# FFN phase: slot plan with empty places for the closing blocks, and synchronisation of the routing steps

A Trainium2 kernel in raw Bass, reviewed for correctness before it was run.

## The reference

~~~python
import numpy as np
import jax
import jax.numpy as jnp
def _softmax(x, axis=-1):
    return jax.nn.softmax(x, axis=axis)
def _gelu(x):
    return jax.nn.gelu(x, approximate=True)
def _silu(x):
    return jax.nn.silu(x)
def _sigmoid(x):
    return jax.nn.sigmoid(x)
def _layernorm(x, axis=-1, eps=1e-05):
    m = jnp.mean(x, axis=axis, keepdims=True)
    v = jnp.var(x, axis=axis, keepdims=True)
    return (x - m) / jnp.sqrt(v + eps)
def _scatter_add(tgt, idx, src, axis=0):
    return tgt.at[idx].add(src)
def _segment_sum(src, seg, n):
    return jax.ops.segment_sum(src, seg, n)
kernel_name = 'mk_sandwich_d1_jaxref_r8_e15035'
def setup_inputs(seed: int=0):
    np.random.seed(seed)
    _w = jnp.asarray
    def _L0_attn_setup():
        import jax, jax.numpy as jnp
        import numpy as np
        B, T, D = (4, 256, 128)
        NUM_HEADS, HEAD_DIM = (16, 64)
        ROPE_THETA = 10000.0
        def precompute_freqs_cis(dim, max_seq_len, theta=10000.0):
            inv_freq = 1.0 / theta ** (jnp.arange(0, dim, 2, dtype=jnp.float32) / dim)
            freqs = jnp.outer(jnp.arange(max_seq_len, dtype=jnp.float32), inv_freq)
            return (jnp.cos(freqs), jnp.sin(freqs))
        def apply_rotary_emb(x, cos, sin):
            c = cos[None, None, :, :]
            s = sin[None, None, :, :]
            x1, x2 = jnp.split(x.astype(jnp.float32), 2, axis=-1)
            return jnp.concatenate([x1 * c - x2 * s, x1 * s + x2 * c], axis=-1).astype(x.dtype)
        key = jax.random.key(seed)
        ks = jax.random.split(key, 5)
        scale = 1.0 / np.sqrt(D)
        return {'x': jax.random.normal(ks[0], (B, T, D), dtype=jnp.float32), 'wq': jax.random.normal(ks[1], (NUM_HEADS * HEAD_DIM, D), dtype=jnp.float32) * scale, 'wk': jax.random.normal(ks[2], (NUM_HEADS * HEAD_DIM, D), dtype=jnp.float32) * scale, 'wv': jax.random.normal(ks[3], (NUM_HEADS * HEAD_DIM, D), dtype=jnp.float32) * scale, 'wo': jax.random.normal(ks[4], (D, NUM_HEADS * HEAD_DIM), dtype=jnp.float32) * scale}
    _L0_attn_in = _L0_attn_setup()
    def _L0_ffn_setup():
        import jax, jax.numpy as jnp
        import numpy as np
        B, S, D = (2, 256, 128)
        E, K, H = (8, 4, 128)
        SH = 2 * H
        def _silu(x):
            return x * jax.nn.sigmoid(x)
        def _swiglu(x, w1, b1, w2, b2):
            return _silu(x @ w1 + b1) * (x @ w2 + b2)
        def _moe(x, gate_w, exp_w1, exp_w3, exp_w2, sh_w1, sh_w3, sh_w2):
            b, s, d = x.shape
            t = b * s
            xt = x.reshape(t, d)
            scores = jax.nn.softmax(xt @ gate_w.T, axis=-1)
            topv, topi = jax.lax.top_k(scores, K)
            topv = topv / jnp.sum(topv, axis=-1, keepdims=True)
            combine = jnp.zeros((t, E), xt.dtype).at[jnp.arange(t)[:, None], topi].set(topv)
            g = _silu(jnp.einsum('td,edh->eth', xt, exp_w1))
            u = jnp.einsum('td,edh->eth', xt, exp_w3)
            yexp = jnp.einsum('eth,ehd->etd', g * u, exp_w2)
            routed = jnp.einsum('te,etd->td', combine, yexp)
            shared = _silu(xt @ sh_w1) * (xt @ sh_w3) @ sh_w2
            return (routed + shared).reshape(b, s, d)
        key = jax.random.key(seed)
        ks = jax.random.split(key, 24)
        f = lambda k, shape: jax.random.normal(k, shape, dtype=jnp.float32) * 0.02
        return {'x': jax.random.normal(ks[0], (B, S, D), dtype=jnp.float32), 'lin0_w': f(ks[1], (D, D)), 'lin0_b': f(ks[2], (D,)), 'swi1_w1': f(ks[3], (D, D)), 'swi1_b1': f(ks[4], (D,)), 'swi1_w2': f(ks[5], (D, D)), 'swi1_b2': f(ks[6], (D,)), 'gate_w': f(ks[7], (E, D)), 'exp_w1': f(ks[8], (E, D, H)), 'exp_w3': f(ks[9], (E, D, H)), 'exp_w2': f(ks[10], (E, H, D)), 'sh_w1': f(ks[11], (D, SH)), 'sh_w3': f(ks[12], (D, SH)), 'sh_w2': f(ks[13], (SH, D)), 'lin1_w': f(ks[14], (D, D)), 'lin1_b': f(ks[15], (D,)), 'swi2_w1': f(ks[16], (D, D)), 'swi2_b1': f(ks[17], (D,)), 'swi2_w2': f(ks[18], (D, D)), 'swi2_b2': f(ks[19], (D,))}
    _L0_ffn_in = _L0_ffn_setup()
    _d = {'L0_attn_x': _L0_attn_in['x'], 'L0_attn_wq': _L0_attn_in['wq'], 'L0_attn_wk': _L0_attn_in['wk'], 'L0_attn_wv': _L0_attn_in['wv'], 'L0_attn_wo': _L0_attn_in['wo'], 'L0_ffn_lin0_w': _L0_ffn_in['lin0_w'], 'L0_ffn_lin0_b': _L0_ffn_in['lin0_b'], 'L0_ffn_swi1_w1': _L0_ffn_in['swi1_w1'], 'L0_ffn_swi1_b1': _L0_ffn_in['swi1_b1'], 'L0_ffn_swi1_w2': _L0_ffn_in['swi1_w2'], 'L0_ffn_swi1_b2': _L0_ffn_in['swi1_b2'], 'L0_ffn_gate_w': _L0_ffn_in['gate_w'], 'L0_ffn_exp_w1': _L0_ffn_in['exp_w1'], 'L0_ffn_exp_w3': _L0_ffn_in['exp_w3'], 'L0_ffn_exp_w2': _L0_ffn_in['exp_w2'], 'L0_ffn_sh_w1': _L0_ffn_in['sh_w1'], 'L0_ffn_sh_w3': _L0_ffn_in['sh_w3'], 'L0_ffn_sh_w2': _L0_ffn_in['sh_w2'], 'L0_ffn_lin1_w': _L0_ffn_in['lin1_w'], 'L0_ffn_lin1_b': _L0_ffn_in['lin1_b'], 'L0_ffn_swi2_w1': _L0_ffn_in['swi2_w1'], 'L0_ffn_swi2_b1': _L0_ffn_in['swi2_b1'], 'L0_ffn_swi2_w2': _L0_ffn_in['swi2_w2'], 'L0_ffn_swi2_b2': _L0_ffn_in['swi2_b2']}
    _x0 = _d['L0_attn_x']
    _d['L0_attn_x'] = jax.random.normal(jax.random.fold_in(jax.random.key(seed), 1), (4, 1024, 128), dtype=_x0.dtype)
    del _x0
    return _d
def reference(L0_attn_x, L0_attn_wq, L0_attn_wk, L0_attn_wv, L0_attn_wo, L0_ffn_lin0_w, L0_ffn_lin0_b, L0_ffn_swi1_w1, L0_ffn_swi1_b1, L0_ffn_swi1_w2, L0_ffn_swi1_b2, L0_ffn_gate_w, L0_ffn_exp_w1, L0_ffn_exp_w3, L0_ffn_exp_w2, L0_ffn_sh_w1, L0_ffn_sh_w3, L0_ffn_sh_w2, L0_ffn_lin1_w, L0_ffn_lin1_b, L0_ffn_swi2_w1, L0_ffn_swi2_b1, L0_ffn_swi2_w2, L0_ffn_swi2_b2):
    def _L0_attn_ref(x, wq, wk, wv, wo):
        import jax, jax.numpy as jnp
        import numpy as np
        B, T, D = (4, 256, 128)
        NUM_HEADS, HEAD_DIM = (16, 64)
        ROPE_THETA = 10000.0
        def precompute_freqs_cis(dim, max_seq_len, theta=10000.0):
            inv_freq = 1.0 / theta ** (jnp.arange(0, dim, 2, dtype=jnp.float32) / dim)
            freqs = jnp.outer(jnp.arange(max_seq_len, dtype=jnp.float32), inv_freq)
            return (jnp.cos(freqs), jnp.sin(freqs))
        def apply_rotary_emb(x, cos, sin):
            c = cos[None, None, :, :]
            s = sin[None, None, :, :]
            x1, x2 = jnp.split(x.astype(jnp.float32), 2, axis=-1)
            return jnp.concatenate([x1 * c - x2 * s, x1 * s + x2 * c], axis=-1).astype(x.dtype)
        batch, seq_len, _ = x.shape
        q = jnp.einsum('btd,od->bto', x, wq, preferred_element_type=jnp.float32)
        k = jnp.einsum('btd,od->bto', x, wk, preferred_element_type=jnp.float32)
        v = jnp.einsum('btd,od->bto', x, wv, preferred_element_type=jnp.float32)
        q = q.reshape(batch, seq_len, NUM_HEADS, HEAD_DIM).transpose(0, 2, 1, 3)
        k = k.reshape(batch, seq_len, NUM_HEADS, HEAD_DIM).transpose(0, 2, 1, 3)
        v = v.reshape(batch, seq_len, NUM_HEADS, HEAD_DIM).transpose(0, 2, 1, 3)
        cos, sin = precompute_freqs_cis(HEAD_DIM, seq_len, ROPE_THETA)
        q = apply_rotary_emb(q, cos, sin)
        k = apply_rotary_emb(k, cos, sin)
        scale = jnp.asarray(HEAD_DIM ** (-0.5), dtype=jnp.float32)
        scores = jnp.einsum('bhid,bhjd->bhij', q, k, preferred_element_type=jnp.float32) * scale
        causal = jnp.tril(jnp.ones((seq_len, seq_len), dtype=bool))
        scores = jnp.where(causal, scores, -jnp.inf)
        probs = jax.nn.softmax(scores, axis=-1).astype(x.dtype)
        out = jnp.einsum('bhij,bhjd->bhid', probs, v, preferred_element_type=jnp.float32).astype(x.dtype)
        out = out.transpose(0, 2, 1, 3).reshape(batch, seq_len, NUM_HEADS * HEAD_DIM)
        out = jnp.einsum('btd,od->bto', out, wo, preferred_element_type=jnp.float32)
        return out
    def _L0_ffn_ref(x, lin0_w, lin0_b, swi1_w1, swi1_b1, swi1_w2, swi1_b2, gate_w, exp_w1, exp_w3, exp_w2, sh_w1, sh_w3, sh_w2, lin1_w, lin1_b, swi2_w1, swi2_b1, swi2_w2, swi2_b2):
        import jax, jax.numpy as jnp
        import numpy as np
        B, S, D = (2, 256, 128)
        E, K, H = (8, 4, 128)
        SH = 2 * H
        def _silu(x):
            return x * jax.nn.sigmoid(x)
        def _swiglu(x, w1, b1, w2, b2):
            return _silu(x @ w1 + b1) * (x @ w2 + b2)
        def _moe(x, gate_w, exp_w1, exp_w3, exp_w2, sh_w1, sh_w3, sh_w2):
            b, s, d = x.shape
            t = b * s
            xt = x.reshape(t, d)
            scores = jax.nn.softmax(xt @ gate_w.T, axis=-1)
            topv, topi = jax.lax.top_k(scores, K)
            topv = topv / jnp.sum(topv, axis=-1, keepdims=True)
            combine = jnp.zeros((t, E), xt.dtype).at[jnp.arange(t)[:, None], topi].set(topv)
            g = _silu(jnp.einsum('td,edh->eth', xt, exp_w1))
            u = jnp.einsum('td,edh->eth', xt, exp_w3)
            yexp = jnp.einsum('eth,ehd->etd', g * u, exp_w2)
            routed = jnp.einsum('te,etd->td', combine, yexp)
            shared = _silu(xt @ sh_w1) * (xt @ sh_w3) @ sh_w2
            return (routed + shared).reshape(b, s, d)
        h = x @ lin0_w + lin0_b
        h = _swiglu(h, swi1_w1, swi1_b1, swi1_w2, swi1_b2)
        h = _moe(h, gate_w, exp_w1, exp_w3, exp_w2, sh_w1, sh_w3, sh_w2)
        h = h @ lin1_w + lin1_b
        h = _swiglu(h, swi2_w1, swi2_b1, swi2_w2, swi2_b2)
        return h
    x = L0_attn_x
    x = x + _layernorm(_L0_attn_ref(_layernorm(x, axis=-1), L0_attn_wq, L0_attn_wk, L0_attn_wv, L0_attn_wo), axis=-1)
    x = x + _layernorm(_L0_ffn_ref(_layernorm(x, axis=-1), L0_ffn_lin0_w, L0_ffn_lin0_b, L0_ffn_swi1_w1, L0_ffn_swi1_b1, L0_ffn_swi1_w2, L0_ffn_swi1_b2, L0_ffn_gate_w, L0_ffn_exp_w1, L0_ffn_exp_w3, L0_ffn_exp_w2, L0_ffn_sh_w1, L0_ffn_sh_w3, L0_ffn_sh_w2, L0_ffn_lin1_w, L0_ffn_lin1_b, L0_ffn_swi2_w1, L0_ffn_swi2_b1, L0_ffn_swi2_w2, L0_ffn_swi2_b2), axis=-1)
    return x
_drawn_inputs = setup_inputs
def setup_inputs(seed=0):
    import zlib
    import numpy as np
    out = dict(_drawn_inputs(seed))
    spreads = {}
    factors = {'L0_ffn_lin0_w': 8.0,
     'L0_ffn_lin0_b': 8.0,
     'L0_ffn_swi1_w1': 8.0,
     'L0_ffn_swi1_b1': 8.0,
     'L0_ffn_swi1_w2': 8.0,
     'L0_ffn_swi1_b2': 8.0,
     'L0_ffn_gate_w': 8.0,
     'L0_ffn_exp_w1': 8.0,
     'L0_ffn_exp_w3': 8.0,
     'L0_ffn_exp_w2': 8.0,
     'L0_ffn_sh_w1': 8.0,
     'L0_ffn_sh_w3': 8.0,
     'L0_ffn_sh_w2': 8.0,
     'L0_ffn_lin1_w': 8.0,
     'L0_ffn_lin1_b': 3.895,
     'L0_ffn_swi2_w1': 5.809,
     'L0_ffn_swi2_w2': 5.51}
    for name, (base, spread) in spreads.items():
        noise = np.random.default_rng([zlib.crc32(name.encode()), seed]).standard_normal(out[name].shape)
        drawn = base * np.exp(spread * noise) if base else spread * noise
        out[name] = jnp.asarray(drawn.astype(out[name].dtype))
    for name, factor in factors.items():
        out[name] = (out[name] * factor).astype(out[name].dtype)
    return out
~~~

## The kernel before

This version failed with a data race:

~~~text
RaceCondition: Single-core race (core 0)
READ(logit) without proper synchronization with prior op WRITE(logit) which is DVE instruction #1698, but this READ is only synchronized with DVE instructions through #1689.
Prior Instruction I-26971 : DVE TensorCopy wait:S[z_ready]>=8 out=[dt.float32@logit_set+96:[[256, 128], [1, 32]]] in=[dt.float32@psZ_set+512:[[1024, 128], [1, 32]]]  update:S[logit_out]++1
Current Instruction I-26978 : DVE TensorReduce out=[dt.float32@small_set:[[64, 128], [1, 16]]] in=[dt.float32@logit_set:[[256, 128], [8, 16], [1, 8]]] op=AluOpType.max axis=AxisListType.X  update:S[route_step]++1
~~~

Parts that the change does not touch are left out, as marked.

~~~python
from contextlib import ExitStack
import numpy as np
import concourse.bass as bass
from concourse import mybir
F32 = mybir.dt.float32
F16 = mybir.dt.float16
BF16 = mybir.dt.bfloat16
ALU = mybir.AluOpType
ACT = mybir.ActivationFunctionType
AX = mybir.AxisListType
P = 128
B, T, D = 4, 1024, 128
HEADS, HD = 16, 64
HALF = HD // 2
GH = P // HALF
GROUPS = HEADS // GH
TT = T // P
NT = B * TT
CH = GH * HD // P
BANK = 512
SCALE = float(HD) ** -0.5
EPS = 1e-5
NEG = -1.0e30
LOWEST = -3.0e38
MSCALE = 64.0
VW = 2 * HD + 2
E, TOPK, H = 8, 4, 128
SH = 2 * H
NC = SH // H
KB = 4
UNITS = [(j, max(j * P, half * BANK), (half + 1) * BANK - max(j * P, half * BANK))
         for half in range(T // BANK) for j in range((half + 1) * BANK // P)]
NU = len(UNITS)
SU = NU * GH
HALVES = T // BANK
HALF_END = {max(i for i, (j, c, w) in enumerate(UNITS) if c // BANK == half): half for half in range(HALVES)}
MAXB = [[(2, 0, 3), (0, 0, 1)], [(6, 4, 3), (4, 4, 1)], [(1, 0, 2), (5, 4, 2)],
        [(3, 0, 4)], [(4, 0, 4)], [(5, 0, 4)], [(6, 0, 4)], [(7, 0, 4)], [(7, 4, 4)]]
NMIX = 3
assert sorted((t, j + i) for bank in MAXB for t, j, n in bank for i in range(n)) == [
    (t, j) for t in range(TT) for j in range(t + 1)]
LO_LAG = 0
LAG = 5
NP_ = 6
NS = 3
ROPE_LAG = 6
SUM_LAG = 2
REST_LAG = 6
LAST = B * GROUPS - 1
QK_STEPS = (0, 2, 8, 11, 18, 18, 26, 28)
V_STEPS = (4, 20, 26, 46)
LN_STEPS = (23, 30)
MX_FIRST, MX_LAST, JOIN_STEP, MT_STEP = 8, 39, 40, 43
TR1_STEPS, WO_STEPS, TR0_STEPS = (11, 15), (19, 21), (32, 36)
QK_EARLY = ((2, 3, 4, 5, 6, 7, 8, 9), (0, 1, 2, 3, 10, 12, 17, 19))
V_EARLY, MX_EARLY = (4, 5, 23, 27), 7
EARLY_STEPS = 12
X_STATS, X_RECIPROCAL, X_NORMAL = 6, 9, 26
Y_STATS, Y_JOIN, Y_ROOT, Y_INVERSE, Y_ADD = 2, 26, 29, 33, 34
Z_JOIN, Z_ROOT, Z_INVERSE, Z_TURN = 12, 17, 20, 23
LO_DVE = (4, 8)
OUT_LAG = 1
NAUX = 3
# ... lines 64 to 120 left out
COUNTS = Counts()
def attention_block(nc, I, M, S):
    steps, at, number = plan()
    last_unit = SU * (LAST + 1) - 1
    HT = TT // 2
    weights = (M.wkq[:, 0], M.wkq[:, 1], M.wv)
    w32 = M.P32[:].rearrange("p a n -> p (a n)").rearrange("p (k n) -> p k n", k=3)
    EARLY = NT - TT
# ... lines 129 to 137 left out
    def taken(eng, item):
        eng.wait_ge(S.aux_free[bank(item)], number[item] // NAUX + 1)
    def ready(eng, item):
        eng.wait_ge(S.aux_ready, number[item] + 1)
    def free(item):
        return S.aux_free[bank(item)]
# ... lines 144 to 150 left out
    def halves_at(s, u, lag=0):
        U = SU * s + u - LAG - lag
# ... lines 153 to 157 left out
    with nc.Block() as blk:
        @blk.tensor
        def _(pe):
# ... lines 161 to 186 left out
            def weighted(U):
# ... lines 188 to 193 left out
                V = M.V[:, s % 2, j, h]
                for k in range(w // P):
                    t = c // P + k
                    O = M.psO[:, n % 2, P * (t % 4):P * (t % 4) + HD + 1]
# ... lines 198 to 204 left out
            def side(item):
                s, kind, *a = item
                X = M.psX[:, bank(item), :]
                p = (s + 1) % 2
                if number[item] >= NAUX:
                    pe.wait_ge(S.aux_free[bank(item)], number[item] // NAUX)
                if kind == "ln":
                    batch, half = a
# ... lines 213 to 291 left out
                mm.then_inc(S.aux_ready, 1)
            pe.wait_ge(S.consts, 2)
            for s, u in steps:
                U = SU * s + u
# ... lines 296 to 299 left out
                if s >= 0 and 0 <= U - LAG <= last_unit:
                    if U == LAG:
                        pe.wait_ge(S.consts, 3)
                    weighted(U - LAG)
                for item in at.get((s, u), []) if s > LAST else []:
                    side(item)
        @blk.scalar
        def _(act):
            def exps(U):
# ... lines 309 to 316 left out
                X = M.psS[:, U % NS, 0:w]
# ... lines 318 to 337 left out
            def side(item):
                s, kind, *a = item
                X = M.psX[:, bank(item), :]
# ... lines 341 to 374 left out
            for s, u in steps:
                U = SU * s + u
# ... lines 377 to 397 left out
        def _(dve):
# ... lines 399 to 403 left out
            def variance(tiles):
# ... lines 405 to 410 left out
                span = slice(tiles[0], tiles[-1] + 1)
                nc.vector.tensor_scalar(M.std[:, span], M.mv[:, span, 1], EPS, None, ALU.add).then_inc(S.var_ready[0], 1)
            def first_normal(half):
                tiles = slice(half * HT, (half + 1) * HT)
# ... lines 415 to 424 left out
            def x_reciprocal():
                dve.wait_ge(S.std_ready[0], 3)
                then(nc.vector.reciprocal(M.rstd[:, TT:NT], M.std[:, TT:NT]))
                nc.vector.scalar_tensor_tensor(out=M.shift[:, TT:NT], in0=M.mv[:, TT:NT, 0], scalar=-1.0,
                                               in1=M.rstd[:, TT:NT], op0=ALU.mult,
                                               op1=ALU.mult).then_inc(S.rstd_ready[0], 1)
            def low(U):
                w = UNITS[U % NU][2]
                dve.wait_ge(S.exp_done, U + 1)
                nc.vector.tensor_tensor(M.Plo[:, U % NP_, 0:w], M.psS[:, U % NS, 0:w], M.Phi[:, U % NP_, 0:w],
                                        ALU.subtract).then_inc(S.lo_dve, 1)
            def side(item):
                s, kind, *a = item
                X = M.psX[:, bank(item), :]
# ... lines 439 to 445 left out
                elif kind == "qk":
# ... lines 447 to 458 left out
                    else:
                        nc.vector.tensor_tensor(M.R4[:, 1, :], X, M.sin[:, cols], ALU.mult)
                        nc.vector.tensor_tensor(M.R4[:, 3, :], X, M.cos[:, cols], ALU.mult).then_inc(free(item), 1)
                        if s == -2:
# ... lines 463 to 465 left out
                            nc.vector.tensor_tensor(M.R[:, 1, :], M.R4[:, 2, :], M.R4[:, 3, :],
                                                    ALU.add).then_inc(S.rope_part, 1)
                elif kind == "v":
                    dve.wait_ge(S.v_hi, 4 * (s + 1) + a[0] + 1)
# ... lines 470 to 494 left out
                elif kind == "wo":
# ... lines 496 to 501 left out
                    else:
                        taken(dve, (s - 1, "wo", a[0]))
                        nc.vector.tensor_tensor(y, X, y, ALU.add).then_inc(free(item), 1)
            def join_max(s):
                last = (s, "mx", GH - 1, len(MAXB) - 1)
                for k in range(NAUX):
                    dve.wait_ge(S.aux_free[(number[last] - k) % NAUX], (number[last] - k) // NAUX + 1)
                nc.vector.tensor_reduce(M.pmax[:, 1, :, 2:7:4], M.pmix[:, :, 0:2, 0:3], AX.X, ALU.max)
                nc.vector.tensor_reduce(M.pmax[:, 1, :, 1:6:4],
# ... lines 511 to 562 left out
            def y_join():
                for n in range(EARLY):
                    last = nc.vector.bn_aggr(M.mv[:, n, :], M.bn[:, n, :])
                y_then(last)
                nc.vector.tensor_scalar(M.std[:, 0:EARLY], M.mv[:, 0:EARLY, 1], EPS, None, ALU.add).then_inc(S.y_var, 1)
            def out_scale(Uw, n):
                head, half = n // HALVES, n % HALVES
                h, own = head % GH, head // GH
                tiles = slice(half * BANK // P, (half + 1) * BANK // P)
                O = M.psO[:, n % 2, :].rearrange("p (t c) -> p t c", c=P)
# ... lines 573 to 587 left out
            for s, u in steps:
                U = SU * s + u
# ... lines 590 to 592 left out
                if s == -1 and u == X_STATS:
                    for b in range(1, B):
                        dve.wait_ge(S.x_load[b + 1], 16)
                    variance(range(TT, NT))
                    dve.wait_ge(S.consts, 3)
                if s == -1 and u == X_RECIPROCAL:
                    x_reciprocal()
# ... lines 600 to 610 left out
        def _(pool):
            def low(U):
                w = UNITS[U % NU][2]
                pool.wait_ge(S.exp_done, U + 1)
                nc.gpsimd.tensor_tensor(M.Plo[:, U % NP_, 0:w], M.P32[:, U % NP_, 0:w], M.Phi[:, U % NP_, 0:w],
                                        ALU.subtract).then_inc(S.lo_pool, 1)
            def rotate(item):
# ... lines 618 to 623 left out
                if s == -2:
                    first.then_inc(S.rope_sum, 1)
                else:
                    nc.gpsimd.tensor_tensor(M.R[:, 1, :], M.R4[:, 2, :], M.R4[:, 3, :],
                                            ALU.add).then_inc(S.rope_sum, 1)
            def rope_lo(item):
                s, kind, which, n, _ = item
# ... lines 631 to 637 left out
            nc.gpsimd.memset(M.maskT[:], 0.0)
            nc.gpsimd.memset(M.maskN[:], 0.0).then_inc(S.consts, 1)
            pool.wait_ge(S.consts, 1)
            for t in (M.ident, M.ident16):
                nc.gpsimd.affine_select(out=t[:], in_=t[:], compare_op=ALU.not_equal, fill=1.0, base=0,
# ... lines 643 to 645 left out
            nc.gpsimd.affine_select(out=M.maskN[:], in_=M.maskN[:], compare_op=ALU.is_ge,
                                    fill=NEG, base=0, pattern=[[-1, P]], channel_multiplier=1).then_inc(S.consts, 1)
            nc.gpsimd.memset(M.scale_row[:], MSCALE)
            nc.gpsimd.memset(M.V[:, :, :, :, 2 * HD:2 * HD + 1].rearrange("p a t h o -> p (a t h) o"), 1.0)
            nc.gpsimd.memset(M.pmax[:], LOWEST).then_inc(S.consts, 1)
            pool.wait_ge(S.w_hi, 1)
            nc.gpsimd.tensor_tensor(weights[0][:, 1, :], w32[:, 0, :], weights[0][:, 0, :],
                                    ALU.subtract).then_inc(S.w_lo_pool, 1)
            for s, u in steps:
                U = SU * s + u
# ... lines 656 to 662 left out
        def _(sp):
# ... lines 664 to 723 left out
            sp.dma_start(M.wo[:], I["wo"]).then_inc(S.wo_in, 16)
            sp.wait_ge(S.consts, 3)
            sp.dma_start(M.K2[HD:HD + 1].rearrange("o a h n -> o (a h n)").rearrange("o (q e) -> o q e", e=HD),
                         M.scale_row[:]).then_inc(S.scale_in, 16)
# ... lines 728 to 746 left out
            sp.wait_ge(S.scores_ready, SU * LAST)
            for j, (we, sh) in enumerate((("exp_w1", "sh_w1"), ("exp_w3", "sh_w3"), ("exp_w2", "sh_w2"))):
                routed, shared = M.we[j][:, 0:E], M.we[j][:, E:E + NC]
                sp.dma_start(routed, I[we].rearrange("e d h -> d e h")).then_inc(S.w_in, 16)
# ... lines 751 to 757 left out
def block_end(nc, S):
    nc.sync.sem_clear(range(S.first, S.last + 1))
    nc.all_engine_barrier()
def phase_attention(nc, I, M, S, sb, ps):
    with ExitStack() as stack:
# ... lines 763 to 790 left out
        block_end(nc, S)
S1_AFTER, GATE_LAG, S2_AFTER = (3, 8, 14, 20), 2, 7
CUTS = (0, 4, 7, 8)
def ffn_plan():
    blocks = NT * P // BANK
    half = blocks // 2
    chunks = [("first", k, 0) for k in range(half)]
    due = []
    def routed(k0, later):
        n = 0
        for k in range(k0, k0 + half):
            for c in range(E):
                chunks.append(("expert", k, c))
                n += 1
                if n in later:
                    chunks.append(("first", later[n], 0))
                for x in [x for x in due if x[0] <= len(chunks)]:
                    due.remove(x)
                    chunks.append(("last", x[1], 0))
            due.append((len(chunks) + S2_AFTER, k))
    def shared(k0):
        for k in range(k0, k0 + half):
            for c in range(NC):
                chunks.append(("expert", k, E + c))
                for x in [x for x in due if x[0] <= len(chunks)]:
                    due.remove(x)
                    chunks.append(("last", x[1], 0))
    shared(0)
    routed(0, {n: half + i for i, n in enumerate(S1_AFTER)})
    shared(half)
    routed(half, {})
    end = len(chunks)
    for x in due:
        chunks.append(("last", x[1], 0))
    at = {}
    number = {c: n for n, c in enumerate(chunks)}
    for k in range(blocks):
        n = number["first", k, 0]
        at.setdefault(max(0, n - 1), []).append(("lin0", k))
        at.setdefault(n + GATE_LAG, []).append(("gate", k))
        if k >= 6:
            at.setdefault(max(0, n - 3), []).append(("turn", k))
        n = number["last", k, 0]
        at.setdefault(n + 2, []).append(("out", k))
        if n >= end:
            at.setdefault(n, []).extend([("moe", k), ("lin1", k)])
        else:
            at.setdefault(n - 3, []).append(("moe", k))
            at.setdefault(n - 2, []).append(("lin1", k))
    order = {"turn": 0, "moe": 1, "lin1": 2, "lin0": 3, "gate": 4, "out": 5}
    for n in at:
        at[n].sort(key=lambda x: (order[x[0]], x[1]))
    return chunks, at
def routing_steps(nc, M, S, R, dve, part, base):
    tiles = slice(part * NT // 2, (part + 1) * NT // 2)
    N = NT // 2
    logit, score, small, more, same, rank = M.logit[:, tiles], R.score, R.small, R.more, R.same, R.rank
    def wide(ap):
        return ap.to_broadcast([P, N, E])
    done = base
    def then(ins):
        nonlocal done
        done += 1
        ins.then_inc(S.route_step, 1)
        dve.wait_ge(S.route_step, done)
    then(nc.vector.tensor_reduce(small[:, 0, :, 0], logit, AX.X, ALU.max))
    nc.vector.tensor_tensor(logit, logit, wide(small[:, 0]), ALU.subtract).then_inc(S.route_shifted, 1)
    yield
    dve.wait_ge(S.route_exp, part + 1)
    then(nc.vector.tensor_reduce(small[:, 1, :, 0], score[:], AX.X, ALU.add))
    then(nc.vector.reciprocal(small[:, 2], small[:, 1]))
    then(nc.vector.tensor_tensor(score[:], score[:], wide(small[:, 2]), ALU.mult))
    yield
    own = score[:].unsqueeze(3).to_broadcast([P, N, E, E])
    other = score[:].unsqueeze(2).to_broadcast([P, N, E, E])
    tri = M.tri[:].unsqueeze(1).to_broadcast([P, N, E, E])
    then(nc.vector.tensor_tensor(same[:], other, own, ALU.is_equal))
    yield
    then(nc.vector.tensor_tensor(same[:], same[:], tri, ALU.mult))
    yield
    then(nc.vector.tensor_tensor(more[:], other, own, ALU.is_gt))
    yield
    then(nc.vector.tensor_tensor(more[:], more[:], same[:], ALU.add))
    yield
    then(nc.vector.tensor_reduce(rank[:], more[:], AX.X, ALU.add))
    yield
    then(nc.vector.tensor_scalar(rank[:], rank[:], TOPK - 0.5, None, ALU.is_lt))
    then(nc.vector.tensor_tensor(rank[:], rank[:], score[:], ALU.mult))
    then(nc.vector.tensor_reduce(small[:, 3, :, 0], rank[:], AX.X, ALU.add))
    yield
    then(nc.vector.reciprocal(small[:, 0], small[:, 3]))
    then(nc.vector.tensor_tensor(M.comb[:, tiles], rank[:], wide(small[:, 0]), ALU.mult))
    yield
ROUTE_STEPS = 15
def ffn_block(nc, M, S, R, out):
    chunks, at = ffn_plan()
    blocks = NT * P // BANK
    TB = BANK // P
    W = len(chunks)
    number = {c: n for n, c in enumerate(chunks)}
    experts = [n for n in range(W) if chunks[n][0] == "expert"]
    expert = {n: e for e, n in enumerate(experts)}
    groups = []
    for n in experts:
        _, k, c = chunks[n]
        if c > E:
            groups[-1].append(n)
        else:
            groups.append([n])
    group_of = {n: o for o, g in enumerate(groups) for n in g}
    ends = {g[-1]: o for o, g in enumerate(groups)}
    items = [x for n in sorted(at) for x in at[n]]
    z = {x: i for i, x in enumerate(items)}
    first_block = {(k, c): groups.index(g) for g in groups for (_, k, c) in [chunks[g[0]]]}
    routes = [number["first", 3, 0] + GATE_LAG, number["first", 7, 0] + GATE_LAG]
    exp_at = [n + 2 for n in routes]
    out_tiles = out.rearrange("b (t p) d -> p (b t) d", p=P)
    cuts_at = [max(n for n in at for x in at[n] if x[0] == "out" and x[1] < CUTS[j + 1]) for j in range(len(CUTS) - 1)]
    LATE = slice(3 * TT, NT)
    LATE_ROOT = 3
    END = cuts_at[-1] + 6
    def Z(x):
        return R.psZ[:, z[x] % 2, :]
    def z_wait(eng, x):
        eng.wait_ge(S.z_ready, z[x] + 1)
    def z_taken(eng, x):
        kind, k = x
        if kind == "turn":
            eng.wait_ge(S.turned_lo, k - 5)
        elif kind == "lin0":
            eng.wait_ge(S.lin0_out, k + 1)
        elif kind == "gate":
            eng.wait_ge(S.logit_out, k + 1)
        elif kind == "moe":
            eng.wait_ge(S.moe_out, k + 1)
        elif kind == "lin1":
            eng.wait_ge(S.lin1_out, k + 1)
        else:
            eng.wait_ge(S.hn_out, k + 1)
    def added_all(k):
        return first_block[k, E - 1] + 1
    with nc.Block() as blk:
        @blk.tensor
        def _(pe):
            def side(x):
                kind, k = x
                X = Z(x)
# ... lines 938 to 944 left out
                elif kind == "lin0":
                    if k == 0:
                        pe.wait_ge(S.lin0_lo, 1)
                    if k >= 6:
                        pe.wait_ge(S.turned_lo, k - 5)
                    for q, (wi, xi) in enumerate([(0, 0), (0, 1), (1, 0)]):
                        mm = nc.tensor.matmul(X, R.w0[:, wi, :], M.HL[:, xi, k // 2, cols], start=q == 0, stop=q == 2)
                elif kind == "gate":
                    pe.wait_ge(S.gated, number["first", k, 0] + 1)
                    for t in range(TB):
                        mm = nc.tensor.matmul(X[:, t * E:(t + 1) * E], R.h1T[:, k % 2, t * P:(t + 1) * P], M.gate[:],
                                              start=True, stop=True)
                elif kind == "moe":
                    pe.wait_ge(S.expert_added, added_all(k))
                    for t in range(TB):
                        mm = nc.tensor.transpose(X[:, t * P:(t + 1) * P], R.moe[:, TB * k + t, :], M.ident[:])
                elif kind == "lin1":
                    pe.wait_ge(S.moe_out, k + 1)
                    mm = nc.tensor.matmul(X, M.wd[:, 3, :], R.mT[:, k % 2, :], start=True, stop=True)
                else:
                    pe.wait_ge(S.gated, number["last", k, 0] + 1)
                    for t in range(TB):
                        mm = nc.tensor.transpose(X[:, t * P:(t + 1) * P], R.h4[:, k % 2, t * P:(t + 1) * P], M.ident[:])
                mm.then_inc(S.z_ready, 1)
            def hidden(n):
                kind, k, c = chunks[n]
                if n >= 2:
                    pe.wait_ge(S.gated, n - 1)
                if kind == "expert":
                    if n == experts[0]:
                        pe.wait_ge(S.ws_lo, 2)
                    pe.wait_ge(S.h1_lo, k + 1)
                    for j, bank in enumerate((R.psG, R.psU)):
                        for q, (wi, xi) in enumerate([(0, 0), (0, 1), (1, 0)]):
                            mm = nc.tensor.matmul(bank[:, n % 2, :], R.ws[:, wi, j, c, :],
                                                  R.h1s[:, xi, k * BANK:(k + 1) * BANK],
                                                  start=q == 0, stop=q == 2)
                        mm.then_inc(S.hidden_mm, 1)
                    return
                if kind == "first":
                    pe.wait_ge(S.lin0_out, k + 1)
                    x, w = R.h0T[:, k % 2, :], 1
# ... lines 987 to 990 left out
                nc.tensor.matmul(R.psU[:, n % 2, :], M.wd[:, w + 1, :], x, start=True,
                                 stop=True).then_inc(S.hidden_mm, 1)
            def back(n):
                if n not in ends:
                    return
                o = ends[n]
                pe.wait_ge(S.hid_lo, expert[n] + 1)
                if o == 0:
                    pe.wait_ge(S.ws_lo, 3)
                if o >= 2:
                    pe.wait_ge(S.expert_added, o - 1)
                for t in range(TB):
                    for m in groups[o]:
                        for q, (hi, wi) in enumerate([(0, 0), (0, 1), (1, 0)]):
                            mm = nc.tensor.matmul(R.psY[:, o % 2, t * P:(t + 1) * P],
                                                  R.hid[:, expert[m] % 4, hi, t * P:(t + 1) * P],
                                                  R.ws[:, wi, 2, chunks[m][2], :],
                                                  start=m == groups[o][0] and q == 0, stop=m == n and q == 2)
                mm.then_inc(S.expert_out, 1)
            for n in range(END):
                for x in at.get(n, []):
                    side(x)
                if n < W:
                    hidden(n)
                if n >= 2:
                    back(n - 2)
        @blk.scalar
        def _(act):
            def root(tiles, count):
                act.wait_ge(S.var_ready[0], count)
                nc.scalar.activation(M.std[:, tiles], M.std[:, tiles], ACT.Sqrt).then_inc(S.std_ready[0], 1)
            def side(x):
                kind, k = x
                if kind == "turn":
                    z_wait(act, x)
                    nc.scalar.copy(M.HL[:, 0, 3, (k - 6) * BANK:(k - 5) * BANK], Z(x)).then_inc(S.turned_hi, 1)
                elif kind == "lin0":
                    z_wait(act, x)
                    if k >= 2:
                        act.wait_ge(S.hidden_mm, 2 * number["first", k - 2, 0] + 2)
                    nc.scalar.activation(R.h0T[:, k % 2, :], Z(x), ACT.Identity,
                                         bias=M.bias[:, 0:1]).then_inc(S.lin0_out, 1)
                elif kind == "moe":
                    z_wait(act, x)
                    if k >= 2:
                        z_wait(act, ("lin1", k - 2))
                    nc.scalar.copy(R.mT[:, k % 2, :], Z(x)).then_inc(S.moe_out, 1)
                elif kind == "lin1":
                    z_wait(act, x)
                    if k >= 2:
                        act.wait_ge(S.hidden_mm, 2 * number["last", k - 2, 0] + 2)
                    nc.scalar.activation(R.h3[:, k % 2, :], Z(x), ACT.Identity,
                                         bias=M.bias[:, 3:4]).then_inc(S.lin1_out, 1)
                elif kind == "out":
                    z_wait(act, x)
                    nc.scalar.copy(R.hn[:, TB * k:TB * k + TB, :].rearrange("p t d -> p (t d)"),
                                   Z(x)).then_inc(S.hn_out, 1)
            def silu(n):
                kind = chunks[n][0]
                act.wait_ge(S.hidden_mm, 2 * n + 1)
                if n >= 2:
                    act.wait_ge(S.gated, n - 1)
                bias = {"first": M.bias[:, 1:2], "last": M.bias[:, 4:5], "expert": 0.0}[kind]
                nc.scalar.activation(R.sg[:, n % 2, :], R.psG[:, n % 2, :], ACT.Silu,
                                     bias=bias).then_inc(S.silu_done, 1)
            def high(n):
                kind, k, c = chunks[n]
                if kind == "last":
                    return
                act.wait_ge(S.gated, n + 1)
                if kind == "first":
                    nc.scalar.copy(R.h1s[:, 0, k * BANK:(k + 1) * BANK], R.h1T[:, k % 2, :]).then_inc(S.h1_hi, 1)
                    return
                e = expert[n]
                if e >= 4:
                    act.wait_ge(S.expert_out, group_of[experts[e - 4]] + 1)
                nc.scalar.copy(R.hid[:, e % 4, 0, :], R.hid32[:, e % 3, :]).then_inc(S.hid_hi, 1)
            def normal(j, tiles):
                act.wait_ge(S.rstd_ready[0], j + 1)
                for t in tiles:
                    nc.scalar.activation(R.hn[:, t, :], R.hn[:, t, :], ACT.Identity, scale=M.rstd[:, t:t + 1],
                                         bias=M.shift[:, t:t + 1]).then_inc(S.normal_ready[0], 1)
            root(LATE, 1)
            for n in range(END):
                for x in at.get(n, []):
                    side(x)
                if n < W:
                    silu(n)
                if n < 3:
                    nc.scalar.copy(R.ws[:, 0, n], M.we[n]).then_inc(S.ws_hi, 1)
                if n == LATE_ROOT:
                    root(LATE, 2)
                if n in exp_at:
                    part = exp_at.index(n)
                    act.wait_ge(S.route_shifted, part + 1)
                    nc.scalar.activation(R.score[:], M.logit[:, part * NT // 2:(part + 1) * NT // 2],
                                         ACT.Exp).then_inc(S.route_exp, 1)
                if 1 <= n <= W:
                    high(n - 1)
                for j, c in enumerate(cuts_at):
                    if n == c + 2:
                        root(slice(TB * CUTS[j], TB * CUTS[j + 1]), 3 + j)
                    if c + 3 <= n < c + 3 + CUTS[j + 1] - CUTS[j]:
                        k = CUTS[j] + n - c - 3
                        normal(j, range(TB * k, TB * k + TB))
        @blk.vector
        def _(dve):
            done = [0]
            def then(ins):
                done[0] += 1
                ins.then_inc(S.stats, 1)
                dve.wait_ge(S.stats, done[0])
            def variance(src, tiles):
                for t in tiles:
# ... lines 1105 to 1107 left out
            def aggregate(tiles):
# ... lines 1109 to 1111 left out
                span = slice(tiles[0], tiles[-1] + 1)
                nc.vector.tensor_scalar(M.std[:, span], M.mv[:, span, 1], EPS, None, ALU.add).then_inc(S.var_ready[0], 1)
            def late_residual():
                dve.wait_ge(S.std_ready[0], 1)
# ... lines 1116 to 1118 left out
                for t in range(3 * TT, NT):
                    last = nc.vector.scalar_tensor_tensor(out=M.y[:, t, :], in0=M.y[:, t, :], scalar=M.rstd[:, t:t + 1],
                                                          in1=R.late[:, t - 3 * TT, :], op0=ALU.mult, op1=ALU.add)
                then(last)
            def late_normal():
# ... lines 1124 to 1128 left out
            def side(x):
# ... lines 1130 to 1135 left out
                elif kind == "gate":
                    z_wait(dve, x)
                    nc.vector.tensor_copy(M.logit[:, TB * k:TB * k + TB, :].rearrange("p t e -> p (t e)"),
                                          Z(x)[:, 0:TB * E]).then_inc(S.logit_out, 1)
            def gated(n):
                kind, k, c = chunks[n]
                dve.wait_ge(S.silu_done, n + 1)
                dve.wait_ge(S.hidden_mm, 2 * n + 2)
                if kind == "expert":
                    e = expert[n]
                    if e >= 3:
                        dve.wait_ge(S.hid_lo, e - 2)
                    nc.vector.tensor_tensor(R.hid32[:, e % 3, :], R.psU[:, n % 2, :], R.sg[:, n % 2, :],
                                            ALU.mult).then_inc(S.gated, 1)
                    return
                if kind == "first":
                    if k >= 2:
                        dve.wait_ge(S.z_ready, z["gate", k - 2] + 1)
# ... lines 1154 to 1159 left out
                nc.vector.scalar_tensor_tensor(out=to, in0=R.psU[:, n % 2, :], scalar=M.bias[:, b:b + 1],
                                               in1=R.sg[:, n % 2, :], op0=ALU.add, op1=ALU.mult).then_inc(S.gated, 1)
            def low(n):
                kind, k, c = chunks[n]
                if kind != "first":
                    return
                cols = slice(k * BANK, (k + 1) * BANK)
                dve.wait_ge(S.h1_hi, k + 1)
                nc.vector.tensor_tensor(R.h1s[:, 1, cols], R.h1T[:, k % 2, :], R.h1s[:, 0, cols],
                                        ALU.subtract).then_inc(S.h1_lo, 1)
            def add(n):
                if n not in ends:
                    return
                _, k, c = chunks[n]
                o = ends[n]
                dve.wait_ge(S.expert_out, o + 1)
                if c >= E:
                    nc.vector.tensor_copy(R.moe[:, TB * k:TB * k + TB, :].rearrange("p t d -> p (t d)"),
                                          R.psY[:, o % 2, :]).then_inc(S.expert_added, 1)
                    return
                if c == 0:
                    for part in range(2):
                        if k >= part * blocks // 2:
                            for _ in routing[part]:
                                pass
                dve.wait_ge(S.expert_added, o)
                for t in range(TB):
                    acc = R.moe[:, TB * k + t, :]
                    last = nc.vector.scalar_tensor_tensor(
                        out=acc, in0=R.psY[:, o % 2, t * P:(t + 1) * P],
                        scalar=M.comb[:, TB * k + t, c:c + 1], in1=acc, op0=ALU.mult, op1=ALU.add)
                last.then_inc(S.expert_added, 1)
            def last_inverse(j):
                tiles = slice(TB * CUTS[j], TB * CUTS[j + 1])
                dve.wait_ge(S.std_ready[0], 3 + j)
                then(nc.vector.reciprocal(M.rstd[:, tiles], M.std[:, tiles]))
                then(nc.vector.tensor_tensor(M.mv[:, tiles, 1], M.mv[:, tiles, 0], M.rstd[:, tiles], ALU.mult))
                nc.vector.tensor_tensor(M.shift[:, tiles], M.shift[:, tiles], M.mv[:, tiles, 1],
                                        ALU.subtract).then_inc(S.rstd_ready[0], 1)
            routing = [routing_steps(nc, M, S, R, dve, part, part * ROUTE_STEPS) for part in range(2)]
            then(nc.vector.tensor_copy(R.w0[:, 0, :], M.wd[:, 0, :]))
            nc.vector.tensor_tensor(R.w0[:, 1, :], M.wd[:, 0, :], R.w0[:, 0, :], ALU.subtract).then_inc(S.lin0_lo, 1)
            variance(M.y, range(3 * TT, NT))
            for n in range(END):
                for x in at.get(n, []):
                    side(x)
                if n < W:
                    gated(n)
                if 1 <= n <= W:
                    low(n - 1)
                if n >= 2:
                    add(n - 2)
                if n == 1:
                    late_residual()
                if n == 2:
                    variance(M.y, range(3 * TT, NT))
                if n == LATE_ROOT + 1:
                    late_normal()
                for part in range(2):
                    if n > routes[part]:
                        next(routing[part], None)
                for x in at.get(n - 1, []):
                    if x[0] == "out":
                        k = x[1]
                        dve.wait_ge(S.hn_out, k + 1)
                        for t in range(TB * k, TB * k + TB):
                            last = nc.vector.bn_stats(M.bn[:, t, :], R.hn[:, t, :])
                        then(last)
                for j, c in enumerate(cuts_at):
                    if n == c + 1:
                        aggregate(range(TB * CUTS[j], TB * CUTS[j + 1]))
                    if n == c + 2:
                        last_inverse(j)
        @blk.gpsimd
        def _(pool):
            nc.gpsimd.memset(M.tri[:], 1.0).then_inc(S.consts, 1)
            pool.wait_ge(S.consts, 1)
            nc.gpsimd.affine_select(out=M.tri[:], in_=M.tri[:], compare_op=ALU.is_ge, fill=0.0, base=-1,
                                    pattern=[[1, E], [-1, E]], channel_multiplier=0).then_inc(S.consts, 1)
            for k in range(3):
                pool.wait_ge(S.ws_hi, k + 1)
                nc.gpsimd.tensor_tensor(R.ws[:, 1, k], M.we[k], R.ws[:, 0, k], ALU.subtract).then_inc(S.ws_lo, 1)
            for n in range(END):
                if n < W and chunks[n][0] == "expert":
                    e = expert[n]
                    pool.wait_ge(S.hid_hi, e + 1)
                    nc.gpsimd.tensor_tensor(R.hid[:, e % 4, 1, :], R.hid32[:, e % 3, :], R.hid[:, e % 4, 0, :],
                                            ALU.subtract).then_inc(S.hid_lo, 1)
                for j, c in enumerate(cuts_at):
                    if c + 4 <= n < c + 4 + CUTS[j + 1] - CUTS[j]:
                        k = CUTS[j] + n - c - 4
                        for t in range(TB * k, TB * k + TB):
                            pool.wait_ge(S.normal_ready[0], t + 1)
                            nc.gpsimd.tensor_tensor(M.y[:, t, :], M.y[:, t, :], R.hn[:, t, :],
                                                    ALU.add).then_inc(S.out_ready, 1)
        @blk.sync
        def _(sp):
            for k in range(blocks):
                sp.wait_ge(S.out_ready, TB * (k + 1))
                sp.dma_start(out_tiles[:, TB * k:TB * k + TB, :], M.y[:, TB * k:TB * k + TB, :]).then_inc(S.stored, 16)
            sp.wait_ge(S.stored, 16 * blocks)
    block_end(nc, S)
def phase_ffn(nc, M, S, sb, ps, out):
    with ExitStack() as stack:
        R = Box()
# ... lines 1265 to 1272 left out
        M.tri = sb(stack, "tri", [P, E, E], F32)
        R.moe = sb(stack, "moe", [P, NT, D], F32)
        R.sg = sb(stack, "sg", [P, 2, BANK], F32)
        R.hid32 = sb(stack, "hid32", [P, 3, BANK], F32)
# ... lines 1277 to 1291 left out
def build(nc, I, out):
    with ExitStack() as top:
        numbers = []
        def sem(name):
            x = top.enter_context(nc.semaphore(name))
            numbers.append(x.num)
            return x
        def sb(stack, name, shape, dt):
            return stack.enter_context(nc.sbuf_tensor(name, shape, dt))
        def ps(stack, name, shape, dt):
            return stack.enter_context(nc.psum_tensor(name, shape, dt))
        S = Box()
# ... lines 1304 to 1379 left out
        M = Box()
# ... lines 1381 to 1397 left out
        M.k_way = nc.dram_tensor("k_way", (4, HALF, GH, T), F16, kind="Internal").ap()
        M.q_way = nc.dram_tensor("q_way", (4, HALF, GH, T), F16, kind="Internal").ap()
        phase_attention(nc, I, M, S, sb, ps)
        phase_ffn(nc, M, S, sb, ps, out)
def rotary_table():
# ... lines 1403 to 1405 left out
    return (np.ascontiguousarray(np.tile(cos.T, (GH, 1))), np.ascontiguousarray(np.tile(sin.T, (GH, 1))))
# ... lines 1407 to 1409 left out
def kernel(**inputs):
# ... lines 1411 to 1422 left out
    I = {name: nc.dram_tensor(f"in_{name}", v.shape, mybir.dt.from_np(v.dtype), kind="ExternalInput").ap()
         for name, v in laid.items()}
    out = nc.dram_tensor("out", (B, T, D), F32, kind="ExternalOutput").ap()
# ... lines 1426 to 1429 left out
~~~

## The change

The FFN plan now separates a chunk's place in the schedule from its running number. Empty places are put before the final "last" chunk, so that its moe transpose and lin1 come after the last expert has been added. PE, ACT, DVE and Pool walk the places, while semaphore counts and ring positions still use the dense chunk number. The routing steps now wait for their four gate copies and for the triangle constant, and the per-part step count is set to the number of counted steps.

~~~diff
--- before.py
+++ after.py
@@ -818,30 +818,30 @@
     shared(0)
     routed(0, {n: half + i for i, n in enumerate(S1_AFTER)})
     shared(half)
     routed(half, {})
-    end = len(chunks)
     for x in due:
+        while len(chunks) < x[0] - 2:
+            chunks.append(None)
         chunks.append(("last", x[1], 0))
+    places = chunks
+    chunks = [c for c in places if c]
     at = {}
-    number = {c: n for n, c in enumerate(chunks)}
+    place = {c: n for n, c in enumerate(places) if c}
     for k in range(blocks):
-        n = number["first", k, 0]
+        n = place["first", k, 0]
         at.setdefault(max(0, n - 1), []).append(("lin0", k))
         at.setdefault(n + GATE_LAG, []).append(("gate", k))
         if k >= 6:
             at.setdefault(max(0, n - 3), []).append(("turn", k))
-        n = number["last", k, 0]
+        n = place["last", k, 0]
         at.setdefault(n + 2, []).append(("out", k))
-        if n >= end:
-            at.setdefault(n, []).extend([("moe", k), ("lin1", k)])
-        else:
-            at.setdefault(n - 3, []).append(("moe", k))
-            at.setdefault(n - 2, []).append(("lin1", k))
+        at.setdefault(n - 2 if n == len(places) - 1 else n - 3, []).append(("moe", k))
+        at.setdefault(n - 1 if n == len(places) - 1 else n - 2, []).append(("lin1", k))
     order = {"turn": 0, "moe": 1, "lin1": 2, "lin0": 3, "gate": 4, "out": 5}
     for n in at:
         at[n].sort(key=lambda x: (order[x[0]], x[1]))
-    return chunks, at
+    return places, chunks, at
 def routing_steps(nc, M, S, R, dve, part, base):
     tiles = slice(part * NT // 2, (part + 1) * NT // 2)
     N = NT // 2
     logit, score, small, more, same, rank = M.logit[:, tiles], R.score, R.small, R.more, R.same, R.rank
@@ -852,8 +852,10 @@
         nonlocal done
         done += 1
         ins.then_inc(S.route_step, 1)
         dve.wait_ge(S.route_step, done)
+    dve.wait_ge(S.logit_out, (part + 1) * N * P // BANK)
+    dve.wait_ge(S.consts, 2)
     then(nc.vector.tensor_reduce(small[:, 0, :, 0], logit, AX.X, ALU.max))
     nc.vector.tensor_tensor(logit, logit, wide(small[:, 0]), ALU.subtract).then_inc(S.route_shifted, 1)
     yield
     dve.wait_ge(S.route_exp, part + 1)
@@ -880,11 +882,12 @@
     yield
     then(nc.vector.reciprocal(small[:, 0], small[:, 3]))
     then(nc.vector.tensor_tensor(M.comb[:, tiles], rank[:], wide(small[:, 0]), ALU.mult))
     yield
-ROUTE_STEPS = 15
+ROUTE_STEPS = 14
 def ffn_block(nc, M, S, R, out):
-    chunks, at = ffn_plan()
+    places, chunks, at = ffn_plan()
+    place = {c: n for n, c in enumerate(places) if c}
     blocks = NT * P // BANK
     TB = BANK // P
     W = len(chunks)
     number = {c: n for n, c in enumerate(chunks)}
@@ -901,15 +904,17 @@
     ends = {g[-1]: o for o, g in enumerate(groups)}
     items = [x for n in sorted(at) for x in at[n]]
     z = {x: i for i, x in enumerate(items)}
     first_block = {(k, c): groups.index(g) for g in groups for (_, k, c) in [chunks[g[0]]]}
-    routes = [number["first", 3, 0] + GATE_LAG, number["first", 7, 0] + GATE_LAG]
+    routes = [place["first", 3, 0] + GATE_LAG, place["first", 7, 0] + GATE_LAG]
     exp_at = [n + 2 for n in routes]
     out_tiles = out.rearrange("b (t p) d -> p (b t) d", p=P)
     cuts_at = [max(n for n in at for x in at[n] if x[0] == "out" and x[1] < CUTS[j + 1]) for j in range(len(CUTS) - 1)]
     LATE = slice(3 * TT, NT)
     LATE_ROOT = 3
     END = cuts_at[-1] + 6
+    def chunk_at(n):
+        return number[places[n]] if 0 <= n < len(places) and places[n] else None
     def Z(x):
         return R.psZ[:, z[x] % 2, :]
     def z_wait(eng, x):
         eng.wait_ge(S.z_ready, z[x] + 1)
@@ -1009,12 +1014,12 @@
                 mm.then_inc(S.expert_out, 1)
             for n in range(END):
                 for x in at.get(n, []):
                     side(x)
-                if n < W:
-                    hidden(n)
-                if n >= 2:
-                    back(n - 2)
+                if chunk_at(n) is not None:
+                    hidden(chunk_at(n))
+                if chunk_at(n - 2) is not None:
+                    back(chunk_at(n - 2))
         @blk.scalar
         def _(act):
             def root(tiles, count):
                 act.wait_ge(S.var_ready[0], count)
@@ -1073,10 +1078,10 @@
             root(LATE, 1)
             for n in range(END):
                 for x in at.get(n, []):
                     side(x)
-                if n < W:
-                    silu(n)
+                if chunk_at(n) is not None:
+                    silu(chunk_at(n))
                 if n < 3:
                     nc.scalar.copy(R.ws[:, 0, n], M.we[n]).then_inc(S.ws_hi, 1)
                 if n == LATE_ROOT:
                     root(LATE, 2)
@@ -1084,10 +1089,10 @@
                     part = exp_at.index(n)
                     act.wait_ge(S.route_shifted, part + 1)
                     nc.scalar.activation(R.score[:], M.logit[:, part * NT // 2:(part + 1) * NT // 2],
                                          ACT.Exp).then_inc(S.route_exp, 1)
-                if 1 <= n <= W:
-                    high(n - 1)
+                if chunk_at(n - 1) is not None:
+                    high(chunk_at(n - 1))
                 for j, c in enumerate(cuts_at):
                     if n == c + 2:
                         root(slice(TB * CUTS[j], TB * CUTS[j + 1]), 3 + j)
                     if c + 3 <= n < c + 3 + CUTS[j + 1] - CUTS[j]:
@@ -1202,14 +1207,14 @@
             variance(M.y, range(3 * TT, NT))
             for n in range(END):
                 for x in at.get(n, []):
                     side(x)
-                if n < W:
-                    gated(n)
-                if 1 <= n <= W:
-                    low(n - 1)
-                if n >= 2:
-                    add(n - 2)
+                if chunk_at(n) is not None:
+                    gated(chunk_at(n))
+                if chunk_at(n - 1) is not None:
+                    low(chunk_at(n - 1))
+                if chunk_at(n - 2) is not None:
+                    add(chunk_at(n - 2))
                 if n == 1:
                     late_residual()
                 if n == 2:
                     variance(M.y, range(3 * TT, NT))
@@ -1239,10 +1244,10 @@
             for k in range(3):
                 pool.wait_ge(S.ws_hi, k + 1)
                 nc.gpsimd.tensor_tensor(R.ws[:, 1, k], M.we[k], R.ws[:, 0, k], ALU.subtract).then_inc(S.ws_lo, 1)
             for n in range(END):
-                if n < W and chunks[n][0] == "expert":
-                    e = expert[n]
+                if chunk_at(n) in expert:
+                    e = expert[chunk_at(n)]
                     pool.wait_ge(S.hid_hi, e + 1)
                     nc.gpsimd.tensor_tensor(R.hid[:, e % 4, 1, :], R.hid32[:, e % 3, :], R.hid[:, e % 4, 0, :],
                                             ALU.subtract).then_inc(S.hid_lo, 1)
                 for j, c in enumerate(cuts_at):
~~~

## The check

The check is the build for the chip, then a run in the instruction-level simulator with its race detector on. The run must end, and the outputs must be finite and agree with the reference within bounds. The ways it can end:

A. it passes
B. a data race: two accesses to the same memory (SBUF, PSUM or DRAM) that nothing orders, a PSUM bank conflict among them
C. a semaphore race: a wait that different increments can meet, or an increment or clear that is not ordered with a wait and can change what the wait sees
D. deadlock or hang: instructions wait on each other for ever, whether the build finds the cycle, the simulator stops, or the run times out
E. NaN or inf turns up in an output or on the way
F. wrong values: finite, but they differ from the reference by more than the check allows
G. a read of memory that was never written or still holds another tile's data, or an access out of bounds
H. the build refuses the kernel: no space, an operand or instruction that the hardware rules do not allow, or a check of the builder such as low-precision accumulation
I. the chip stops the program with an error

## The review, before the run

**Logit read.** DVE writes `M.logit` in the gate copies, each incrementing `S.logit_out`, and the max reduce reads it. The new wait is `(part + 1) * N * P // BANK`, which is 16*128/512 = 4 and then 8. Gates 0..3 sit at places 2..5 and `routes[0]` = 5, so the first `next` comes at place 6. Gate 7 sits at 38 and part 1 starts at 39. DVE issues every counted copy before its own wait, so the read is ordered and cannot block.

**Triangle.** Pool increments `S.consts` after the memset and again after `affine_select`. `dve.wait_ge(S.consts, 2)` covers the second. The attention counts are removed by `sem_clear` before the barrier.

**Step count.** The `then` calls number 1 + 3 + 1 + 1 + 1 + 1 + 1 + 3 + 2 = 14. Part 1 starts from base 14 and its first wait is 15, which its own reduce reaches. The shift increments `route_shifted` instead, and DVE picks it up again through `route_exp`.

**Score reuse.** ACT's second Exp overwrites `R.score` after `route_shifted` >= 2. That increment follows all waited steps of part 0. The generator yields 9 times, over places 6..14, and `add` of expert (0,0) at place 14 drains it. Part 1 runs at 39..47 and is first needed at 62.

**Places.**
- Chunks 0..94 are dense. The remaining due entry is (102, 7), so None fills 95..99 and "last" 7 stands at place 100 with number 95.
- `chunk_at` returns None for holes. Callers test `is not None`, so chunk 0 is kept, and `None in expert` is false.
- After the holes, high, low, back and add of chunk 95 all return early.

**Tail deadlock.**
- Expert 94 has `back` and `add` at place 96. moe 7 is at 98, lin1 7 at 99, hidden(95) at 100 and out 7 at 102.
- PE waits for `expert_added` 72 at place 98, after its own `back(94)`. With moe at place 95, PE would have waited there before issuing that `back`.
- `cuts_at` is 60, 95, 102 and `END` is 108. The last root is at 104, normal at 105 and Pool's addition at 106, all inside the loop.
- normal(1) runs at 98..100 on ACT after the side item, and its `rstd_ready` 2 comes from DVE place 97. No cycle appears.

**Rings.**
- psG, psU and sg are indexed by chunk number modulo 2 and guarded by `S.gated, n - 1`. Numbers stay contiguous across the holes.
- psY waits for `expert_added` >= o-1.
- hid (4 slots) waits for `expert_out`, and hid32 (3 slots) for `hid_lo` >= e-2. The shared pair split by "last" 3 (chunks 57 and 59) still closes at place 61, before high(62) at place 63.
- psZ alternates by item order. The tail order is out 6, moe 7, lin1 7, out 7, each with a consumer count.
- h0T and h3 waits use `number`, which matches the `hidden_mm` increments of two per chunk.

**Same-engine reads on DVE.** `low` is ordered through `h1_hi`, routed `add` through `expert_added`, comb through `then`, and `last_inverse` through `std_ready` and `then`. ACT's in-place normal is ordered through `rstd_ready`, which follows `hn_out`.

**Stores.** Tiles reach `normal_ready` in the order 0..15, 16..27, 28..31, which matches Pool's `t + 1` waits. SP waits on `out_ready` and on the full 128 of `stored`.

**Values.** The strict lower triangle (i - j - 1 >= 0) breaks ties towards the lower index, as top_k does. Every tile of logit and comb is written before it is read. The arithmetic is not changed.

**Least trust.** The earlier run stopped at about place 6. The later FFN stages, the turn items (25 and 33) above all, have not been shown to run in this form, and some of their lines are left out. Small gate differences could also flip a top-4 choice.

Chances: A 70%, B 12%, C 2%, D 5%, E 1%, F 7%, G 1%, H 1%, I 1%.

Forecast: A

## The result

The version passed the check. It also gave the right result on a Trainium2 chip.

## Why

The earlier run decides the first point. Its race was the max reduce of routing part 0 reading `M.logit` one place after a gate copy on the same engine, with two `gated` multiplies between them and no wait that covers the copy. The copy wrote at offset 96, which is 4 tiles * 8 experts * k with k = 3, and it waited for `z_ready` 8. Gate 3 is item 7 after four lin0 items and three gates, so it is the copy of place 5; the reduce is issued at place 6. Queue order on DVE did not count as order. The Trainium skill's "VectorE: DVE Perf Modes" agrees that the pipeline drain does not make a same-engine read after a write safe.

**Logit.** `dve.wait_ge(S.logit_out, (part + 1) * N * P // BANK)` asks for 4, then 8. Each copy increments `S.logit_out` itself, and copies 0..3 and 4..7 are issued by places 5 and 38, before the waits at 6 and 39. Without `(part + 1)`, part 1 would pass at 4 and leave the copy of gate 7, one place before the reduce, in the reported pattern.

**Step count.** The generator has 14 `then` calls; the shift signals `route_shifted` instead. With `ROUTE_STEPS = 15`, part 1 would have raised `S.route_step` to 15 with its first reduce and then waited for 16. The only engine that raises it is the one waiting. The race stopped the earlier run before that point, so this hang is not run.

**Last moe.** PE waits in `side` for `pe.wait_ge(S.expert_added, added_all(k))`, which is 72 for block 7. DVE raises that count in `add(94)` after `expert_out`, which PE raises in `back(94)` at place 96. In each place `side` comes before `back`. The old plan put moe 7 at place 95, so PE's wait stood ahead of the `back` it depended on; that deadlock is also not run. Five empty places now put "last" 7 at 100, moe at 98 and lin1 at 99. At place 96 moe would still stand before `back(94)`, so by this wait the place of "last" 7 could be one lower and no more.

**Place against number.** The two differ for one chunk only: "last" 7 has place 100 and number 95. Engines walk places through `chunk_at`, while semaphores and ring slots use the number. For out 7, PE waits for `S.gated` at `number["last", k, 0] + 1`, which is 96, and there are 96 increments. With `place` the wait would be 101 and never met. `is not None` keeps chunk 0, whose number is falsy.

**Tail.** The cuts are 60, 95 and 102, so `END` is 108. The last root is at 104, normal at 105 and Pool's addition at 106, all inside the loop. For cut 1, DVE aggregates at 96, ACT takes the root at 97, DVE inverts at 97 and ACT normalises from 98. No engine waits on something later in its own list.

**Score and comb.** ACT's second Exp waits for `route_shifted` 2, which DVE issues after the waited steps of part 0. `add` of expert (0,0) at place 14 empties the generator before it reads `M.comb`. Without that, `comb` would be issued after its reader, since `next` stands below `add` in the loop.

The pass settles the version as a whole. It does not show which of the corrections were needed apart from the logit wait. `dve.wait_ge(S.consts, 2)` orders the `tri` read, but whether its absence would have been reported is not run.

## On a chip

The chip run gave the right result, so little is left open for this version. A simulator pass alone does not show that a missing same-engine wait is harmless on silicon: the Trainium skill's "VectorE: DVE Perf Modes" reports stale reads between consecutive DVE instructions without a semaphore.

## The review in hindsight

The forecast was right. Two steps decided it. The first was counting the `then` calls to 14 and checking that part 1's first wait, 15, is met by its own reduce. The second was laying out the tail with real places: "PE waits for `expert_added` 72 at place 98, after its own `back(94)`." That step also named the deadlock in the earlier plan, which the race had hidden.

Separating place from number, and checking that only chunk 95 differs, closed the risk that a semaphore target had moved with the holes.

One detail is loose. The review says the generator runs "over places 6..14, and `add` of expert (0,0) at place 14 drains it". Since `add` stands before `next` in the loop, the ninth segment, with `M.comb`, is issued by the drain and not by the `next` of place 14. This does not alter the verdict, but it is the reason the drain is needed.

The remaining doubt was put on the turn items and on top-4 flips; the pass answers both for the inputs tested.

## What to carry to other kernels

When a race report stops a run early, count the rest of the code as well: here a step total and a late wait, both reached only after the reported place, would by count have hung. When empty slots are put into a schedule, keep two indices apart, the place for walking the loop and the dense number for semaphore targets and ring slots, and work out the items where they differ. For a wait near the end of a list, trace what satisfies it through the other engines back to the instruction of the waiting engine that it depends on, and compare the two in that engine's code order. On DVE, check that a read of what an earlier DVE instruction wrote is ordered by a semaphore wait, direct or through another engine, or by an explicit drain, even though the queue is in order.
